# A change to a kernel

A Trainium2 kernel in raw Bass. Each change is traced through the code before it is run; then its result is given, and at the end why.

## The inputs

The reference program's inputs, by name, type and shape:

~~~text
x: float32 [2, 2048, 512]
ctx_1024: float32 [2, 128, 512]
mask_BxS2_ik0: int32 [2, 128]
g_xattn: float32 [1]
g_ffn: float32 [1]
L0_xattn_w_q: float32 [512, 512]
L0_xattn_w_kv: float32 [512, 1024]
L0_xattn_w_proj: float32 [512, 512]
L0_xattn_b_proj: float32 [512]
L0_xattn_g_x: float32 [512]
L0_xattn_b_x: float32 [512]
L0_xattn_g_kv: float32 [512]
L0_xattn_b_kv: float32 [512]
L0_ffn_ln_gamma: float32 [512]
L0_ffn_ln_beta: float32 [512]
L0_ffn_fc1_q: int32 [512, 2048]
L0_ffn_fc1_scales: float32 [4, 2048]
L0_ffn_fc1_bias: float32 [2048]
L0_ffn_fc2_q: int32 [2048, 512]
L0_ffn_fc2_scales: float32 [16, 512]
L0_ffn_fc2_bias: float32 [512]
~~~

## The kernel

This version passes the check below. Parts that the changes do not touch are left out, as marked.

~~~python
from contextlib import ExitStack
import numpy as np
import concourse.bass as bass
from concourse import mybir
F32 = mybir.dt.float32
F32R = mybir.dt.float32r
F16 = mybir.dt.float16
BF16 = mybir.dt.bfloat16
I32 = mybir.dt.int32
ALU = mybir.AluOpType
ACT = mybir.ActivationFunctionType
AX = mybir.AxisListType
P = 128
HEAD = 32
HG = P // HEAD
CHUNK = 512
# ... lines 17 to 25 stand in the diff
        eng.wait_ge(semaphore, count)
def build(nc, x, ctx, mask, g_xattn, g_ffn, w_q, w_kv, w_proj, b_proj, g_x, b_x, g_kv, b_kv,
          ln_gamma, ln_beta, fc1_q, fc1_scales, fc1_bias, fc2_q, fc2_scales, fc2_bias, out):
    B, S, D = x.shape
    KEYS = ctx.shape[1]
    F = fc1_q.shape[1]
    KB = D // P
    FB = F // P
    TT = CHUNK // P
    NCHUNK = B * S // CHUNK
    SCALE = HEAD ** -0.5
    assert B == 2 and KEYS == P and KB == HG and FB % 4 == 0 and NCHUNK % 2 == 0
    rows = "b (c t p) d -> b c t p d"
    x_tiles = x.rearrange(rows, t=TT, p=P)
    out_chunks = out.rearrange("b (c t p) d -> b c p t d", t=TT, p=P)
# ... lines 41 to 46 left out
    with ExitStack() as whole:
# ... lines 48 to 51 left out
        gx_c, bx_c, gkv_c, bkv_c, lng_c, lnb_c = (cols[:, KB * n:KB * n + KB] for n in range(6))
        b1_c = cols[:, 6 * KB:6 * KB + FB]
        gates = sb("gates", [P, 2], F32)
        half_gate = sb("half_gate", [P, 1], F32)
# ... lines 56 to 67 left out
        maxima = [sb(f"maxima{n}", [P, TT, HG], F32) for n in range(2)]
        ffn_scales = sb("ffn_scales", [P, D], F32)
        most, w1_scale, w2_scale, y_scale, y_unscale, z_unscale = (
            ffn_scales[:, at:at + n] for at, n in ((0, 4), (4, 1), (5, 1), (6, 1), (7, 1), (8, 1)))
        inv_most, y_bound = ffn_scales[:, 9:12], ffn_scales[:, 12:13]
        h_gain, h_shift = ffn_scales[:, 16:16 + KB], ffn_scales[:, 16 + KB:16 + 2 * KB]
# ... lines 74 to 84 left out
        w1_loaded, w2_loaded = ([whole.enter_context(nc.semaphore(f"w{w}_loaded{n}")) for n in range(FB // GROUP)]
# ... lines 86 to 126 left out
        def weights(dve, w, n):
# ... lines 128 to 132 left out
            nc.vector.scalar_tensor_tensor(out=full, in0=integers, scalar=-128.0, in1=scales,
                                           op0=ALU.add, op1=ALU.mult).then_inc(w_ready, 1)
            after(dve, w_hi_ready, at + 1)
            nc.vector.scalar_tensor_tensor(out=lo, in0=full, scalar=(w1_scale, w2_scale)[w], in1=hi,
                                           op0=ALU.mult, op1=ALU.subtract).then_inc((w1_ready, w2_ready)[w], 1)
# ... lines 138 to 145 left out
        with ExitStack() as attn:
# ... lines 147 to 154 left out
            k_hi = ab("k_hi", [P, KB, B, HG, KEYS], F32R)
            k_pack = ab("k_pack", [P, HG, KB, B * KEYS], F32R)
            max_row = [ab(f"max_row{n}", [HG, CHUNK], F32R) for n in range(2)]
# ... lines 158 to 167 left out
def attention(nc, env):
    g = env.get
    eps, pause, pool_pause, x1_stored = g("eps"), g("pause"), g("pool_pause"), g("x1_stored")
    (wq_hi, wq_lo, wp_hi, wp_lo, k_hi, k_pack, v_parts, fill_col, scale16, bp_rows, max_row, ident, expo,
     gx_c, bx_c, gkv_c, bkv_c, x_chunks, x_tiles, x1_tiles, ctx, mask, cols, gates, half_gate, b2_rows) = (g(n) for n in (
         "wq_hi", "wq_lo", "wp_hi", "wp_lo", "k_hi", "k_pack", "v_parts", "fill_col", "scale16", "bp_rows",
         "max_row", "ident", "expo", "gx_c", "bx_c", "gkv_c", "bkv_c", "x_chunks", "x_tiles", "x1_tiles", "ctx", "mask",
         "cols", "gates", "half_gate", "b2_rows"))
    B, D, KB, FB, TT, KEYS, NCHUNK, SCALE = (g(n) for n in ("B", "D", "KB", "FB", "TT", "KEYS", "NCHUNK", "SCALE"))
    maxima, q_dram, all_ones = g("maxima"), g("q_dram"), g("all_ones")
    inv_most, y_bound = g("inv_most"), g("y_bound")
    most, w1_scale, w2_scale, y_scale, y_unscale, z_unscale, h_gain, h_shift, ht_hi, ht_lo = (g(n) for n in (
        "most", "w1_scale", "w2_scale", "y_scale", "y_unscale", "z_unscale", "h_gain", "h_shift", "ht_hi", "ht_lo"))
    (x_in, x_norm, xt_f, xt_hi, xt_lo, stats, mean_var, ln_a, ln_r1, ln_b, ln_c, ln_r2, ln_s2, ln_r, u_scale, lng_c, lnb_c,
     x1_chunks) = (g(n) for n in ("x_in", "x_norm", "xt_f", "xt_hi", "xt_lo", "stats", "mean_var", "ln_a", "ln_r1", "ln_b",
                                  "ln_c", "ln_r2", "ln_s2", "ln_r", "u_scale", "lng_c", "lnb_c", "x1_chunks"))
    vectors = [g(n) for n in ("g_x", "b_x", "g_kv", "b_kv", "ln_gamma", "ln_beta", "fc1_bias")]
    NV = 6 * KB + FB
    UNITS = NCHUNK * KB
    PER = 2 * KB
    LOOPS = UNITS // PER
    AHEAD = KB + 2
    FIRST, LAST = -2 * KB, UNITS + 6
    PACK = 3 * HEAD + 1
    with ExitStack() as scope:
# ... lines 193 to 198 left out
        q_pack = [sb(f"q_pack{n}", [P, HG, CHUNK], F32R) for n in range(2)]
# ... lines 200 to 220 left out
        p_f = [sb(f"p_f{n}", [P, CHUNK], F32) for n in range(HG)]
        p_hi = [sb(f"p_hi{n}", [P, CHUNK], F16) for n in range(HG)]
        p_lo = [sb(f"p_lo{n}", [P, CHUNK], F16) for n in range(HG)]
# ... lines 224 to 234 left out
        ps_s = [psum("ps_s0"), psum("ps_s1")]
# ... lines 236 to 239 left out
        ps_k, ps_v = [ps_s[0], ps_s[1], ps_den, ps_max[0]], [ps_o, ps_den]
# ... lines 241 to 251 left out
        scales_loaded, row_most_ready, most_turned, diagonal_ready, most_spread, most_ready, scales_ready = (sem(n) for n in (
            "scales_loaded", "row_most_ready", "most_turned", "diagonal_ready", "most_spread", "most_ready", "scales_ready"))
# ... lines 254 to 266 left out
        def real(i, k, n):
            return not isinstance(i, int) or 0 <= PER * i + k < n
# ... lines 269 to 272 left out
        def every_step(eng, step, setup):
            for k in range(FIRST, PER):
                if k in setup:
                    setup[k]()
                step(0, k)
            with eng.Fori(1, LOOPS - 1) as i:
                for k in range(PER):
                    step(i, k)
            for k in range(LAST - PER * (LOOPS - 1)):
                step(LOOPS - 1, k)
        def load_vectors(eng, which):
            for n in which:
                v, at = vectors[n], n * KB
                eng.dma_start(vec_rows[at:at + v.shape[0] // P, :], v.rearrange("(n p) -> n p", p=P)).then_inc(vec_loaded, 16)
        def x_rows(c):
            return x_in if c % 2 == 0 else x_norm
        def normal_rows(i, c):
            return x_rows(c) if real(i, KB * c, UNITS) else x_norm
        def in_tail(i, k):
            return isinstance(i, int) and PER * i + k >= UNITS - 3
        def lo_counts(i, k):
            v = PER * i + k
            more = max(0, v + 1 - (UNITS - 3)) if isinstance(i, int) else 0
            return HG // 2 * (v + 1 + more), HG // 2 * (v + 1 - more)
        def lo_taken(i, k, j):
            v = PER * i + k
            if in_tail(i, k):
                return p_lo_dve, lo_counts(i, k - 1)[0] + j + 1
            return p_lo_dve if j < HG // 2 else p_lo_pool, HG // 2 * v + j % (HG // 2) + 1
        def last_pair(i, k):
            return isinstance(i, int) and PER * i + k >= UNITS - 2
        def residual(i, k):
            return xt_f[k % 2][:, :] if last_pair(i, k) else x_res[k % 2][:, :]
        def proj_bank(i, k):
            return ps_qm if not real(i, k + KB, UNITS) and k % 2 else ps_xp
        block = scope.enter_context(nc.Block())
        @block.sync
        def _(sp):
# ... lines 311 to 320 left out
            def step(i, k):
# ... lines 322 to 328 left out
                if isinstance(i, int) and PER * i + tile == 0:
# ... lines 330 to 353 left out
            def pack_maxima(i, k):
# ... lines 355 to 357 left out
                for j in range(HG):
# ... lines 359 to 367 left out
            def pack_queries(i, k):
                v = PER * i + k
                after(sp, q_stored[k % 2], 16 * 2 * (before_in_slot(i, k) + 1))
                after(sp, s_done, HG * (v - 1))
                for n, part in enumerate((0, 1, 0)):
                    sp.dma_start(q_pack[k % 2][head_rows(n), :, :].bitcast(F32),
                                 q_dram[k % 2][part, :, :].rearrange("(j d) n -> d j n", j=HG)).then_inc(q_packed[k % 2], 16)
            def pack_keys():
                sp.wait_ge(k_top_ready, 1)
                for j in range(HG):
# ... lines 378 to 384 left out
                for j in range(HG):
# ... lines 386 to 404 left out
        def _(pe):
            def queries(i, k, blocks):
                v, c, m = PER * i + k, (k // KB) % 2, k % KB
                if 0 in blocks:
                    after(pe, xt_hi_ready, KB * (2 * i + k // KB + 1))
                    after(pe, xt_lo_ready, KB * (2 * i + k // KB + 1))
                    after(pe, q_lo_ready, v)
                block = slice(m * P, (m + 1) * P)
                last = split_product(nc, ps_qm[:, :], [(wq_hi[:, n, block], wq_lo[:, n, block]) for n in range(KB)],
                                     [(xt_hi[c][:, n, :], xt_lo[c][:, n, :]) for n in range(KB)], blocks)
                if KB - 1 in blocks:
                    last.then_inc(q_done, 1)
# ... lines 417 to 426 left out
            def turn_maxima(i, k):
                v = PER * i + k
                after(pe, max_taken, TT * (v + 1))
                for t in range(TT):
                    last = nc.tensor.transpose(ps_max[1][0:HG, t * P:(t + 1) * P], maxima[k % 2][:, t, :], ident[:, :])
                last.then_inc(max_turned, 1)
            def scores(i, k, j):
                v, b, m = PER * i + k, (k // KB) % 2, k % KB
                if j == 0:
                    if isinstance(i, int) and v == 0:
                        pe.wait_ge(v_scaled, 1)
                        pe.wait_ge(most_ready, 1)
                        pe.wait_ge(k_pack_loaded, 16 * 3 * HG)
                        pe.wait_ge(minus_ones, 1)
                    after(pe, q_packed[k % 2], 16 * 3 * (before_in_slot(i, k) + 1))
                    after(pe, max_packed[k % 2], 16 * HG * (before_in_slot(i, k) + 1))
                after(pe, p_hi_ready, HG * v + j - 1)
                nc.tensor.matmul(ps_s[j % 2][:, :], k_pack[0:PACK, j, m, b * KEYS:(b + 1) * KEYS], q_pack[k % 2][0:PACK, j, :],
                                 start=True, stop=True).then_inc(s_done, 1)
            def weighted_values(i, k):
                v, b, m = PER * i + k, (k // KB) % 2, k % KB
                after(pe, p_hi_ready, HG * (v + 1))
# ... lines 449 to 452 left out
                for n, (part, probs) in enumerate(terms):
                    for j in range(HG):
                        h = HG * m + j
                        nc.tensor.matmul(ps_o[HEAD * j:HEAD * (j + 1), :], part[:, b, h * HEAD:(h + 1) * HEAD], probs[j][:, :],
                                         start=(n == 0), stop=(n == len(terms) - 1))
                for n, probs in enumerate((p_hi, p_lo)):
                    for j in range(HG):
# ... lines 460 to 462 left out
            def turn_x(i, k):
                job, n = PER * i + k, k % KB
                after(pe, norm_ready, TT * (2 * i + k // KB + 1))
                after(pe, xt_f_ready, job)
                after(pe, x1_ready, job - AHEAD - 5)
                for t in range(TT):
                    last = nc.tensor.transpose(ps_xp[:, t * P:(t + 1) * P], normal_rows(i, k // KB)[:, t, n * P:(n + 1) * P],
                                               ident[:, :])
                last.then_inc(xt_turned, 1)
            def project(i, k, blocks):
# ... lines 473 to 475 left out
                after(pe, o_lo_ready, KB * chunk + max(blocks) + 1)
                if 0 in blocks:
                    after(pe, x1_ready, tile if real(i, k + KB - 1, UNITS) else tile - 1)
                    turned = tile + 5 + AHEAD + 1
                    after(pe, xt_f_ready, min(turned, UNITS + KB) if isinstance(i, int) else turned)
                tokens = slice(t * P, (t + 1) * P)
                last = split_product(nc, proj_bank(i, k)[:, :], [(o_hi[c][:, n, tokens], o_lo[c][:, n, tokens]) for n in range(KB)],
                                     [(wp_hi[:, n, :], wp_lo[:, n, :]) for n in range(KB)], blocks)
                if KB - 1 in blocks:
                    last.then_inc(proj_done, 1)
            def step(i, k):
                first, second = range(KB // 2), range(KB // 2, KB)
                if real(i, k + 1, UNITS):
                    scores_for_max(i, k + 1, (0, 1))
                if real(i, k + 2, UNITS):
# ... lines 491 to 499 stand in the diff
                if real(i, k + 1, UNITS):
                    turn_maxima(i, k + 1)
                if real(i, k, UNITS):
                    scores(i, k, 0)
                    scores(i, k, 1)
                if real(i, k - 5, UNITS) and not real(i, k - 5 + KB, UNITS):
                    if k % 2:
                        for blocks in (first, second):
# ... lines 508 to 517 stand in the diff
                    scores(i, k, 3)
            def turn_context():
                pe.wait_ge(ident_ready, 1)
                pe.wait_ge(vec_loaded, 16 * len(vectors))
                nc.tensor.transpose(ps_cols[:, 0:NV], vec_rows[:, :], ident[0:NV, 0:NV]).then_inc(vec_t, 1)
                pe.wait_ge(ctx_normed, 1)
                for k in range(KB):
                    if k >= 2:
                        pe.wait_ge(ctx_t_ready, k - 1)
                    for b in range(B):
                        last = nc.tensor.transpose(ps_ctx[k % 2][:, b * KEYS:(b + 1) * KEYS], ctx_sb[:, b, k * P:(k + 1) * P],
                                                   ident[:, :])
                    last.then_inc(ctx_turned, 1)
                pe.wait_ge(ctx_t_ready, KB)
            def keys(m):
# ... lines 533 to 550 left out
            def first_maxima():
                values()
                pe.wait_ge(row_most_ready, 1)
                nc.tensor.transpose(ps_s[1][0:4, 0:P], row_most[:, :], ident[:, :]).then_inc(most_turned, 1)
                pe.wait_ge(k_hi_loaded, 16 * HG)
            def first_scores():
                pe.wait_ge(v_bounded, 1)
                nc.tensor.matmul(ps_s[0][:, 0:1], all_ones[:, 0:P], v_bound[:, :], start=True, stop=True).then_inc(v_summed, 1)
                pe.wait_ge(diagonal_ready, 1)
                nc.tensor.matmul(ps_s[1][:, 0:4], all_ones[0:4, 0:P], diagonal[:, :], start=True, stop=True).then_inc(most_spread, 1)
# ... lines 561 to 569 left out
        def _(act):
# ... lines 571 to 575 left out
            def probabilities(i, k, j):
                v, b = PER * i + k, (k // KB) % 2
                if isinstance(i, int) and v == 0 and j == 0:
                    act.wait_ge(fill_ready, 1)
                    act.wait_ge(setup_over, 2)
                after(act, s_done, HG * v + j + 1)
                after(act, *lo_taken(i, k - 1, j))
                nc.scalar.activation(p_f[j][:, :], ps_s[j % 2][:, :], ACT.Exp, bias=fill_col[:, b:b + 1]).then_inc(p_f_ready, 1)
                after(act, pv_done, v)
                nc.scalar.activation(p_hi[j][:, :], ps_s[j % 2][:, :], ACT.Exp, bias=fill_col[:, b:b + 1]).then_inc(p_hi_ready, 1)
            def take_x(i, k):
                job, n = PER * i + k, k % KB
                gain, shift, hi = (gx_c, bx_c, xt_hi) if real(i, k, UNITS) else (h_gain, h_shift, ht_hi)
                if not real(i, k, UNITS):
                    act.wait_ge(scales_ready, 1)
                after(act, xt_turned, job + 1)
                after(act, q_done, KB * (2 * i + k // KB - 1))
                nc.scalar.activation(hi[k // KB % 2][:, n, :], ps_xp[:, :], ACT.Identity, bias=shift[:, n:n + 1],
                                     scale=gain[:, n:n + 1]).then_inc(xt_hi_ready, 1)
                after(act, xt_lo_ready, job - 1)
                nc.scalar.activation(xt_f[n % 2][:, :], ps_xp[:, :], ACT.Identity, bias=shift[:, n:n + 1],
                                     scale=gain[:, n:n + 1]).then_inc(xt_f_ready, 1)
            def take_maxima(i, k):
                v = PER * i + k
                after(act, max_turned, v + 1)
                after(act, max_packed[k % 2], 16 * HG * before_in_slot(i, k))
                nc.scalar.copy(max_row[k % 2][:, :], ps_max[1][0:HG, :]).then_inc(max_row_ready, 1)
            def outputs_hi(i, k):
                v, c, m = PER * i + k, (k // KB) % 2, k % KB
                after(act, o_f_ready, v + 1)
                if m == 0:
                    after(act, proj_done, KB * (2 * i + k // KB - 1))
                nc.scalar.copy(o_hi[c][:, m, :], o_f[k % 2][:, :]).then_inc(o_hi_ready, 1)
            def step(i, k):
                if real(i, k + 2, UNITS):
                    take_queries(i, k + 2)
                if real(i, k + AHEAD, UNITS + KB):
                    take_x(i, k + AHEAD)
                if real(i, k + 1, UNITS):
                    take_maxima(i, k + 1)
                if real(i, k, UNITS):
                    for j in range(HG):
                        probabilities(i, k, j)
                if real(i, k - 1, UNITS):
                    outputs_hi(i, k - 1)
                if isinstance(i, int):
                    last_steps(PER * i + k)
            def small_loads():
                load_vectors(act, range(5, len(vectors)))
                act.dma_start(gates[:, 0:1], g("g_xattn").partition_broadcast(P)).then_inc(gate_loaded, 16)
                act.dma_start(gates[:, 1:2], g("g_ffn").partition_broadcast(P)).then_inc(gate_loaded, 16)
                act.dma_start(mask_rows[:, :], mask.rearrange("b k -> (b k)").partition_broadcast(P)).then_inc(mask_loaded, 16)
                act.dma_start(scales_all[:, 0, :], g("fc1_scales").rearrange("g (a c) -> (g a) c", c=FB * D // P)).then_inc(scales_loaded, 16)
                act.dma_start(scales_all[:, 1, :], g("fc2_scales").rearrange("g (a c) -> (g a) c", c=FB * D // P)).then_inc(scales_loaded, 16)
                for b in range(B):
                    act.dma_start(mask_col[:, b:b + 1], mask[b, :].rearrange("(k a) -> k a", a=1)).then_inc(mask_loaded, 16)
                act.wait_ge(gate_loaded, 32)
                nc.scalar.activation(gates[:, :], gates[:, :], ACT.Tanh).then_inc(tanh_ready, 1)
                act.wait_ge(tanh_ready, 1)
                nc.scalar.mul(half_gate[:, :], gates[:, 1:2], 0.5).then_inc(tanh_ready, 1)
# ... lines 636 to 643 left out
            def projection_weights():
# ... lines 645 to 650 left out
                nc.scalar.activation(b2_rows[:, :], b2_rows[:, :], ACT.Identity, scale=half_gate[:, :])
# ... lines 652 to 656 left out
            def last_steps(u):
# ... lines 658 to 660 left out
                if u == UNITS:
                    act.wait_ge(s_done, HG * UNITS)
# ... lines 663 to 669 left out
        def _(dve):
            def take_max(i, k, tiles):
                v = PER * i + k
                after(dve, max_turned, v - 1)
                for t in tiles:
                    after(dve, max_done, TT * v + t + 1)
                    nc.vector.reduce_max(maxima[k % 2][:, t, :], ps_max[t % 2][:, :].rearrange("p (j n) -> p j n", j=HG),
                                         AX.X).then_inc(max_taken, 1)
            def queries_lo(i, k):
# ... lines 679 to 681 left out
                nc.vector.scalar_tensor_tensor(out=q_lo[k % 2][:, :], in0=ps_qm[:, :], scalar=SCALE,
                                               in1=q_hi[k % 2][:, :].bitcast(F32), op0=ALU.mult, op1=ALU.subtract
# ... lines 684 to 693 left out
            def normalise(i, k):
# ... lines 695 to 698 left out
                nc.vector.tensor_tensor(o_f[k % 2][:, :], ps_o[:, :], inv_den[:, :], ALU.mult).then_inc(o_f_ready, 1)
            def probabilities_lo(i, k, j):
                v = PER * i + k
                if isinstance(i, int) and v == 0 and j == 0:
                    dve.wait_ge(setup_over, 2)
                after(dve, p_f_ready, HG * v + j + 1)
                after(dve, p_hi_ready, HG * v + j + 1)
# ... lines 706 to 713 left out
            def row_stats(i, c, tiles=range(TT)):
                if not real(i, KB * c, UNITS + KB):
                    return
                chunk = 2 * i + c
                after(dve, x_loaded[c % 2], 16 * (i + c // 2 + 1))
                for t in tiles:
                    nc.vector.bn_stats(stats[:, t, :], x_rows(c)[:, t, :]).then_inc(stats_some, 1)
                if TT - 1 not in tiles:
                    return
                after(dve, rstd_ready, chunk)
                after(dve, stats_some, TT * (chunk + 1))
                nc.vector.memset(pause[:, :], 0.0)
                for t in range(TT):
                    last = nc.vector.bn_aggr(mean_var[:, t, :], stats[:, t, :])
                last.then_inc(stats_ready, 1)
            def normalise_rows(i, c, tiles=range(TT)):
                chunk = 2 * i + c
                after(dve, rstd_ready, chunk + 1)
                after(dve, stats_ready, chunk + 1)
                if not real(i, KB * c, UNITS):
                    dve.wait_ge(xt_turned, UNITS)
                for t in tiles:
                    nc.vector.tensor_scalar(normal_rows(i, c)[:, t, :], x_rows(c)[:, t, :], mean_var[:, t, 0:1], ln_r[:, t:t + 1],
                                            ALU.subtract, ALU.mult).then_inc(norm_ready, 1)
# ... lines 738 to 744 stand in the diff
                if k % KB == 1 and spread:
                    normalise_rows(i, c, range(TT // 2 + half, TT // 2 + half + 1))
                if k % KB == 1 and not spread and real(i, KB * c, UNITS + KB) and half == 1:
                    normalise_rows(i, c)
            def step(i, k):
                if real(i, k + 1, UNITS):
                    take_max(i, k + 1, (0, 1))
                if real(i, k - 6, UNITS):
                    add_residual(i, k - 6)
                if real(i, k + 1, UNITS):
                    take_max(i, k + 1, (2, 3))
                if k == FIRST:
                    row_stats(i, 0)
# ... lines 758 to 763 stand in the diff
                if real(i, k, UNITS):
                    probabilities_lo(i, k, 0)
                    probabilities_lo(i, k, 1)
                if real(i, k - 1, UNITS):
                    normalise(i, k - 1)
                if real(i, k, UNITS) and in_tail(i, k):
                    probabilities_lo(i, k, 2)
                    probabilities_lo(i, k, 3)
                if isinstance(i, int):
                    last_steps(PER * i + k)
            done = [0]
            def link(ins):
                done[0] += 1
                ins.then_inc(dve_step, 1)
                dve.wait_ge(dve_step, done[0])
            def context_rows():
# ... lines 780 to 783 left out
                link(last)
# ... lines 785 to 788 left out
                for b in range(B):
                    last = nc.vector.tensor_scalar(ctx_sb[:, b, :], ctx_sb[:, b, :], ctx_mv[:, b, 0:1], ctx_r[:, b:b + 1],
                                                   ALU.subtract, ALU.mult)
# ... lines 792 to 794 left out
            def masks():
                dve.wait_ge(mask_loaded, 16 * (1 + B))
                nc.vector.tensor_scalar(masked[:, :], mask_rows[:, :], 0.0, None, ALU.is_equal)
                link(nc.vector.tensor_scalar(valid[:, :], mask_rows[:, :], 0.0, None, ALU.not_equal))
                link(nc.vector.reduce_sum(n_valid[:, :], valid[:, :].rearrange("p (b k) -> p b k", b=B), AX.X))
                nc.vector.tensor_scalar(some_valid[:, :], n_valid[:, :], 1.0, None, ALU.min)
                link(nc.vector.tensor_scalar(divisor[:, :], n_valid[:, :], 1.0, None, ALU.max))
                link(nc.vector.reciprocal(inv_divisor[:, :], divisor[:, :]))
                link(nc.vector.tensor_scalar(fill_a[:, :], mask_col[:, :], 0.0, FILL, ALU.is_equal, ALU.mult))
                nc.vector.tensor_tensor(fill_col[:, :], fill_a[:, :], some_valid[:, :], ALU.mult).then_inc(fill_ready, 1)
            def scale_maxima():
                dve.wait_ge(scales_loaded, 32)
                dve.wait_ge(cols_ready, 1)
                nc.vector.reduce_max(row_most[:, 0:1], cols[:, 4 * KB:6 * KB], AX.X, apply_absolute_value=True)
                for n in range(2):
                    nc.vector.reduce_max(row_most[:, 1 + n:2 + n], scales_all[:, n, :], AX.X, apply_absolute_value=True)
                nc.vector.reduce_max(row_most[:, 3:4], cols[:, 6 * KB:NV], AX.X, apply_absolute_value=True).then_inc(row_most_ready, 1)
            def scale_maximum():
# ... lines 813 to 836 stand in the diff
                nc.vector.tensor_tensor(wq_lo[:, half, :], wq_raw[:, half, :], wq_hi[:, half, :].bitcast(F32),
                                        ALU.subtract).then_inc(wq_lo_ready, 1)
                for m in range(KB):
                    dve.wait_ge(k_done, m + 1)
                    last = nc.vector.tensor_tensor(k_full[:, m, :], ps_k[m][:, 0:B * KEYS], valid[:, :], ALU.mult)
                    last.then_inc(k_taken, 1)
            def key_means():
                dve.wait_ge(k_taken, KB)
                link(nc.vector.reduce_sum(k_sum[:, :, :], k_full[:, :, :].rearrange("p m (b k) -> p m b k", b=B), AX.X))
                for b in range(B):
                    last = nc.vector.tensor_scalar(k_mean[:, :, b], k_sum[:, :, b], inv_divisor[:, b:b + 1], None, ALU.mult)
                link(last)
                for m in range(KB):
                    for b in range(B):
                        keys = slice(b * KEYS, (b + 1) * KEYS)
                        last = nc.vector.scalar_tensor_tensor(
                            out=k_full[:, m, keys], in0=masked[:, keys], scalar=k_mean[:, m, b:b + 1],
                            in1=k_full[:, m, keys], op0=ALU.mult, op1=ALU.add)
                link(last)
                nc.vector.tensor_copy(k_top[:, :, :], k_full[:, :, :]).then_inc(k_top_ready, 1)
                dve.wait_ge(k_top_ready, 1)
                nc.vector.tensor_tensor(k_rest[:, :, :], k_full[:, :, :], k_top[:, :, :].bitcast(F32), ALU.subtract).then_inc(k_rest_ready, 1)
            def value_bound():
                for b in range(B):
                    dve.wait_ge(v_done, b + 1)
                    last = nc.vector.reduce_max(v_most[:, b:b + 1], ps_v[b][:, :], AX.X, apply_absolute_value=True)
# ... lines 863 to 888 stand in the diff
                tile = PER * i + k
                if last_pair(i, k):
                    pool.wait_ge(last_res_loaded[k % 2], 16)
                else:
                    after(pool, res_loaded[k % 2], 8 * (tile - k % 2) + 16)
                nc.gpsimd.tensor_tensor(residual(i, k), residual(i, k), bp_rows[:, :], ALU.add).then_inc(res_biased, 1)
            def outputs_lo(i, k):
                v, c, m = PER * i + k, (k // KB) % 2, k % KB
                after(pool, o_hi_ready, v + 1)
                if m == 0:
                    after(pool, proj_done, KB * (2 * i + k // KB - 1))
                nc.gpsimd.tensor_tensor(o_lo[c][:, m, :], o_f[k % 2][:, :], o_hi[c][:, m, :].bitcast(F32),
                                        ALU.subtract).then_inc(o_lo_ready, 1)
            def x_lo(i, k):
                c, n, chunk = k // KB, k % KB, 2 * i + k // KB
# ... lines 904 to 911 left out
            def probabilities_lo(i, k, j):
                v = PER * i + k
                if isinstance(i, int) and v == 0 and j == 2:
                    pool.wait_ge(setup_over, 2)
                after(pool, p_f_ready, HG * v + j + 1)
                after(pool, p_hi_ready, HG * v + j + 1)
                nc.gpsimd.tensor_tensor(p_lo[j][:, :], p_f[j][:, :], p_hi[j][:, :], ALU.subtract).then_inc(p_lo_pool, 1)
            def row_scales(i, c):
                if not real(i, KB * c, UNITS + KB):
                    return
                chunk = 2 * i + c
                after(pool, stats_ready, chunk + 1)
                after(pool, norm_ready, TT * chunk)
                var = mean_var[:, :, 1]
                nc.gpsimd.tensor_tensor(ln_a[:, :], var, eps[:, :], ALU.add).then_inc(ln_step, 1)
                after(pool, ln_step, 6 * chunk + 1)
                nc.gpsimd.tensor_tensor(ln_r1[:, :], ln_a[:, :], expo[:, 0, :], ALU.pow).then_inc(ln_step, 1)
                after(pool, ln_step, 6 * chunk + 2)
                nc.gpsimd.tensor_tensor(ln_b[:, :], var, ln_r1[:, :], ALU.mult).then_inc(ln_step, 1)
                after(pool, ln_step, 6 * chunk + 3)
                nc.gpsimd.tensor_tensor(ln_c[:, :], ln_b[:, :], ln_r1[:, :], ALU.mult).then_inc(ln_step, 1)
                after(pool, ln_step, 6 * chunk + 4)
                nc.gpsimd.tensor_tensor(ln_a[:, :], ln_c[:, :], eps[:, :], ALU.add).then_inc(ln_step, 1)
                after(pool, ln_step, 6 * chunk + 5)
                nc.gpsimd.tensor_tensor(ln_r2[:, :], ln_a[:, :], expo[:, 0, :], ALU.pow).then_inc(ln_step, 1)
                after(pool, ln_step, 6 * chunk + 6)
                nc.gpsimd.tensor_tensor(ln_r[:, :], ln_r1[:, :], ln_r2[:, :], ALU.mult).then_inc(rstd_ready, 1)
            def sum_scales():
                pool.wait_ge(tanh_ready, 2)
                nc.gpsimd.tensor_tensor(ln_s2[:, :], ln_a[:, :], expo[:, 1, :], ALU.pow).then_inc(ln_step, 1)
                pool.wait_ge(ln_step, 6 * NCHUNK + 7)
                nc.gpsimd.tensor_tensor(u_scale[:, :], ln_s2[:, :], gates[:, 1:2].to_broadcast([P, TT]), ALU.mult)
            def step(i, k):
                if real(i, k + AHEAD, UNITS + KB):
                    x_lo(i, k + AHEAD)
                if real(i, k - 5, UNITS):
# ... lines 948 to 960 stand in the diff
            def link(ins):
                done[0] += 1
                ins.then_inc(pool_step, 1)
                pool.wait_ge(pool_step, done[0])
            def constants():
                link(nc.gpsimd.memset(ident[:, :], 0.0))
                nc.gpsimd.affine_select(out=ident[:, :], in_=ident[:, :], compare_op=ALU.not_equal, fill=1.0, base=0,
                                        pattern=[[-1, P]], channel_multiplier=1).then_inc(ident_ready, 1)
                nc.gpsimd.memset(all_ones[:, :], 1.0)
                nc.gpsimd.memset(expo[:, 1, :], 0.5)
                nc.gpsimd.memset(eps[:, :], EPS)
                link(nc.gpsimd.memset(expo[:, 0, :], -0.5))
                nc.gpsimd.memset(k_pack[3 * HEAD:PACK, :, :, :].bitcast(F32), -1.0).then_inc(minus_ones, 1)
                pool.wait_ge(minus_ones, 1)
                pool.wait_ge(ctx_stats, 1)
                link(nc.gpsimd.tensor_scalar(var_eps[:, :], ctx_mv[:, :, 1], EPS, None, ALU.add))
# ... lines 977 to 982 left out
            def second_scales():
                row_scales(0, 1)
# ... lines 985 to 996 left out
def feed_forward(nc, env):
    g = env.get
    eps, pause, act_pause = g("eps"), g("pause"), g("act_pause")
    w1_loaded, w2_loaded, y_scale, y_unscale, z_unscale, lng_c, lnb_c = (g(n) for n in (
        "w1_loaded", "w2_loaded", "y_scale", "y_unscale", "z_unscale", "h_gain", "h_shift"))
    (gates, half_gate, expo, b2_rows, ident, b1_c, x1_chunks, out_chunks, load_w1, load_w2) = (g(n) for n in (
         "gates", "half_gate", "expo", "b2_rows", "ident", "b1_c", "x1_chunks", "out_chunks", "load_w1", "load_w2"))
# ... lines 1004 to 1010 left out
    D, KB, FB, TT, NCHUNK, GROUP = (g(n) for n in ("D", "KB", "FB", "TT", "NCHUNK", "GROUP"))
    LAG = 2
    PER = 2 * FB
    STEPS = NCHUNK * FB
    LOOPS = STEPS // PER
    with ExitStack() as scope:
# ... lines 1017 to 1025 left out
        (stats_some, stats_ready, ln_step, scales_ready, norm_ready, sum_ready, base_ready, h_turned, h_f_ready,
# ... lines 1027 to 1038 left out
        def real(i, k):
            return not isinstance(i, int) or 0 <= PER * i + k < STEPS
# ... lines 1041 to 1044 left out
        def _(sp):
            def step(i, k):
                c, f = k // FB, k % FB
                if isinstance(i, int) and i == 0 and k == -2:
# ... lines 1049 to 1052 left out
                if isinstance(i, int) and i == 0 and k == LOAD + 1:
# ... lines 1054 to 1057 left out
                if isinstance(i, int) and i == 0 and k == LOAD + 4:
                    sp.wait_ge(w2_ready, 4)
                    load_w2(sp, 3)
                if f == LOAD and real(i, FB * (c + 1)):
                    chunk = 2 * i + c + 1
                    if isinstance(i, int) and i == 0 and c == 0:
# ... lines 1064 to 1087 left out
        def _(pe):
            def hidden(i, k):
                s, c, f = PER * i + k, (k // FB) % 2, k % FB
                if isinstance(i, int) and i == 0 and k < FB:
# ... lines 1092 to 1099 left out
            def sums(i, k):
                s, f = PER * i + k, k % FB
                if isinstance(i, int) and i == 0 and k < FB:
# ... lines 1103 to 1134 left out
        def _(act):
            def step(i, k):
# ... lines 1137 to 1143 left out
                if isinstance(i, int) and i == 0 and k in w_steps and k >= 0:
                    weights_hi(act, *w_steps[k])
                if TURN <= k % FB < TURN + KB and real(i, FB * (k // FB + 1)):
# ... lines 1147 to 1151 left out
                    nc.scalar.activation(ht_f[n % 2][:, :], ps_h[n % 2][:, :], ACT.Identity, bias=lnb_c[:, n:n + 1],
                                         scale=lng_c[:, n:n + 1]).then_inc(h_f_ready, 1)
            nc.scalar.activation(act_pause[:, :], half_gate[:, :], ACT.Silu)
            every_step(act, step)
        @block.vector
        def _(dve):
            def split_hidden(i, k):
                s, f = PER * i + k, k % FB
                if isinstance(i, int) and s == 0:
# ... lines 1161 to 1164 left out
                nc.vector.tensor_scalar(y_hi[f % 4][:, :], y_f[f % 2][:, :], y_scale, None, ALU.mult).then_inc(y_hi_ready, 1)
                after(dve, y_hi_ready, s + 1)
                nc.vector.scalar_tensor_tensor(out=y_lo[f % 4][:, :], in0=y_f[f % 2][:, :], scalar=y_scale, in1=y_hi[f % 4][:, :],
                                               op0=ALU.mult, op1=ALU.subtract).then_inc(y_lo_ready, 1)
# ... lines 1169 to 1176 left out
            def take_sums(i, c):
                chunk = 2 * i + c
                after(dve, base_ready, TT * (chunk + 1))
                for t in range(TT):
# ... lines 1181 to 1185 left out
                    nc.vector.scalar_tensor_tensor(out=out_t, in0=ps_z[t][:, :], scalar=z_unscale, in1=out_t,
                                                   op0=ALU.mult, op1=ALU.add).then_inc(out_ready, 1)
            def step(i, k):
# ... lines 1189 to 1193 left out
                if isinstance(i, int) and i == 0 and k in w_steps and k >= 0:
# ... lines 1195 to 1198 left out
                if f == STATS:
# ... lines 1200 to 1203 left out
                    after(dve, scales_ready, chunk - 1)
# ... lines 1205 to 1209 left out
                if f == NORM:
                    after(dve, scales_ready, chunk)
                    after(dve, h_turned, KB * (chunk - 1))
                    after(dve, sum_ready, TT * chunk)
                    for t in range(TT):
                        nc.vector.tensor_scalar(x1_norm[:, t, :], x1[b][:, t, :], mean_var[:, t, 0:1], ln_r[:, t:t + 1],
                                                ALU.subtract, ALU.mult).then_inc(norm_ready, 1)
                if TURN <= f < TURN + KB:
                    split_h(i, c + 1, f - TURN)
                if f == BASE:
                    for t in range(TT):
                        after(dve, norm_ready, TT * (chunk - 1) + t + 1)
                        nc.vector.scalar_tensor_tensor(out=x1[b][:, t, :], in0=x1_norm[:, t, :], scalar=u_scale[:, t:t + 1],
                                                       in1=x1[b][:, t, :], op0=ALU.mult, op1=ALU.add).then_inc(sum_ready, 1)
            every_step(dve, step)
        @block.gpsimd
        def _(pool):
            def step(i, k):
# ... lines 1228 to 1231 left out
                if f == SCALES:
# ... lines 1233 to 1241 left out
                    nc.gpsimd.tensor_tensor(ln_b[:, :], var, ln_r1[:, :], ALU.mult).then_inc(ln_step, 1)
                    after(pool, ln_step, steps + 3)
                    nc.gpsimd.tensor_tensor(ln_c[:, :], ln_b[:, :], ln_r1[:, :], ALU.mult).then_inc(ln_step, 1)
# ... lines 1245 to 1250 left out
                    nc.gpsimd.tensor_tensor(u_scale[:, :], ln_s2[:, :], gates[:, 1:2].to_broadcast([P, TT]), ALU.mult)
                    nc.gpsimd.tensor_tensor(ln_r[:, :], ln_r1[:, :], ln_r2[:, :], ALU.mult).then_inc(scales_ready, 1)
# ... lines 1253 to 1274 left out
~~~

## The check

Each version is built for the chip and then run in the instruction-level simulator with its race detector on. The run must end, and the outputs must be finite and agree with the reference within bounds. A version can fail by a data race, a semaphore race, a deadlock, NaN or inf, wrong values, a read of memory that it has not written, or a refusal by the build. The simulator fills memory that was never written with NaN and refuses most reads of bytes that still belong to an earlier tile.

## Change 1, to the kernel above

~~~diff
--- before.py
+++ after.py
@@ -17,9 +17,9 @@
 EPS = 1e-5
 FILL = -1e9
 V_RANGE = 16384.0
-W_RANGE = 0.125
+W_RANGE = 2.0 ** -8
 H_RANGE = 356.0
-Y_RANGE = 32768.0
+Y_RANGE = 256.0
 Y_BOUND = 131072.0
 def after(eng, semaphore, count):
     if not isinstance(count, int) or count > 0:
@@ -491,9 +491,10 @@
                     queries(i, k + 2, first)
                 if real(i, k + 1, UNITS):
                     scores_for_max(i, k + 1, (2, 3))
-                if real(i, k + 2, UNITS):
+                unprojected = isinstance(i, int) and 0 <= PER * i + k < 5
+                if real(i, k + 2, UNITS) and not unprojected:
                     queries(i, k + 2, second)
-                if real(i, k + AHEAD, UNITS + KB):
+                if real(i, k + AHEAD, UNITS + KB) and not unprojected:
                     turn_x(i, k + AHEAD)
                 if real(i, k - 1, UNITS):
                     weighted_values(i, k - 1)
@@ -508,10 +509,14 @@
                             project(i, k - 5, blocks)
                             project(i, k - 4, blocks)
                     return
+                if unprojected:
+                    queries(i, k + 2, second)
                 if real(i, k - 5, UNITS):
                     project(i, k - 5, first)
                 if real(i, k, UNITS):
                     scores(i, k, 2)
+                if unprojected:
+                    turn_x(i, k + AHEAD)
                 if real(i, k - 5, UNITS):
                     project(i, k - 5, second)
                 if real(i, k, UNITS):
@@ -738,7 +743,11 @@
             def rows_in_step(i, k, half):
                 c = k // KB + 2
                 spread = not isinstance(i, int) or 2 * i + c >= 2 and real(i, KB * c, UNITS)
-                if k % KB == 3 and (not isinstance(i, int) or 2 * i + c + 1 >= 2):
+                if isinstance(i, int) and PER * i + k in (0, 1):
+                    if half == 1:
+                        row_stats(0, 2) if k == 0 else normalise_rows(0, 2)
+                    return
+                if k % KB == 3 and (not isinstance(i, int) or 2 * i + c + 1 > 2):
                     row_stats(i, c + 1, range(TT // 2 * half, TT // 2 * (half + 1)))
                 if k % KB == 0 and spread and half == 1:
                     normalise_rows(i, c, range(TT // 2))
@@ -758,6 +767,8 @@
                 rows_in_step(i, k, 0)
                 if real(i, k + 2, UNITS):
                     queries_lo(i, k + 2)
+                if isinstance(i, int) and PER * i + k == 0:
+                    value_rest()
                 rows_in_step(i, k, 1)
                 if real(i, k - 1, UNITS):
                     invert_sums(i, k - 1)
@@ -813,24 +824,28 @@
                 dve.wait_ge(most_turned, 1)
                 link(nc.vector.reduce_max(top[:, :], ps_s[1][0:4, 0:P], AX.X))
                 nc.vector.tensor_scalar(diagonal[:, :], ident[0:4, 0:4], top[:, :], None, ALU.mult).then_inc(diagonal_ready, 1)
-            def ffn_numbers():
+            def weight_scales():
                 dve.wait_ge(most_ready, 1)
                 link(nc.vector.tensor_scalar(most, most, 1e-30, None, ALU.max))
                 link(nc.vector.reciprocal(inv_most[:, 0:3], most[:, 0:3]))
                 nc.vector.tensor_scalar(w1_scale, inv_most[:, 1:2], W_RANGE, None, ALU.mult)
                 nc.vector.tensor_scalar(w2_scale, inv_most[:, 2:3], W_RANGE, None, ALU.mult)
-                nc.vector.tensor_scalar(h_gain, lng_c, inv_most[:, 0:1], H_RANGE, ALU.mult, ALU.mult)
-                nc.vector.tensor_scalar(h_shift, lnb_c, inv_most[:, 0:1], H_RANGE, ALU.mult, ALU.mult)
                 link(nc.vector.tensor_tensor(y_unscale, most[:, 0:1], most[:, 1:2], ALU.mult))
+            def hidden_bound():
                 link(nc.vector.scalar_tensor_tensor(out=y_bound, in0=y_unscale, scalar=Y_BOUND, in1=most[:, 3:4],
                                                     op0=ALU.mult, op1=ALU.add))
                 link(nc.vector.tensor_scalar(y_unscale, y_unscale, 1.0 / (W_RANGE * H_RANGE), None, ALU.mult))
+                link(nc.vector.tensor_scalar(y_bound, y_bound, 1e-30, None, ALU.max))
                 link(nc.vector.reciprocal(y_scale, y_bound))
+            def hidden_scales():
                 link(nc.vector.tensor_scalar(y_scale, y_scale, Y_RANGE, None, ALU.mult))
                 link(nc.vector.tensor_tensor(z_unscale, y_bound, most[:, 2:3], ALU.mult))
                 dve.wait_ge(tanh_ready, 2)
-                nc.vector.tensor_scalar(z_unscale, z_unscale, half_gate[:, :], 1.0 / (W_RANGE * Y_RANGE),
-                                        ALU.mult, ALU.mult).then_inc(scales_ready, 1)
+                nc.vector.tensor_scalar(z_unscale, z_unscale, half_gate[:, :], 1.0 / (W_RANGE * Y_RANGE), ALU.mult, ALU.mult)
+            def row_gain():
+                nc.vector.tensor_scalar(h_gain, lng_c, inv_most[:, 0:1], H_RANGE, ALU.mult, ALU.mult)
+            def row_shift():
+                nc.vector.tensor_scalar(h_shift, lnb_c, inv_most[:, 0:1], H_RANGE, ALU.mult, ALU.mult).then_inc(scales_ready, 1)
             def key_parts():
                 dve.wait_ge(wq_hi_ready, 1)
                 half = slice(0, KB // 2)
@@ -863,26 +878,27 @@
                 link(last)
                 link(nc.vector.tensor_tensor(v_bound[:, :], v_most[:, 0:1], v_most[:, 1:2], ALU.add))
                 nc.vector.tensor_scalar(v_bound[:, :], v_bound[:, :], 1e-30, None, ALU.max).then_inc(v_bounded, 1)
-            def value_parts():
+            def value_scale():
                 dve.wait_ge(v_summed, 1)
                 link(nc.vector.reciprocal(v_bound[:, :], ps_s[0][:, 0:1]))
                 link(nc.vector.tensor_scalar(scale16[:, :], all_ones[:, 0:HEAD], v_bound[:, :], V_RANGE, ALU.mult, ALU.mult))
                 nc.vector.tensor_copy(v_scale[:, :], scale16[:, 0:1]).then_inc(v_scaled, 1)
+                dve.wait_ge(most_spread, 1)
+                nc.vector.tensor_copy(most, ps_s[1][:, 0:4]).then_inc(most_ready, 1)
+            def value_rest():
                 dve.wait_ge(v_scaled, 1)
                 for b in range(B):
                     dve.wait_ge(v_first, b + 1)
                     last = nc.vector.scalar_tensor_tensor(out=v_parts[1][:, b, :], in0=ps_v[b][:, :], scalar=v_scale[:, :],
                                                           in1=v_parts[0][:, b, :], op0=ALU.mult, op1=ALU.subtract)
                 last.then_inc(v_ready, 1)
-                dve.wait_ge(most_spread, 1)
-                nc.vector.tensor_copy(most, ps_s[1][:, 0:4]).then_inc(most_ready, 1)
                 nc.vector.memset(pause[:, :], 0.0).then_inc(setup_over, 1)
             def last_steps(u):
                 if u in (UNITS + 1, UNITS + 3):
                     dve.wait_ge(proj_done, UNITS - KB)
                     g("weights")(dve, 0, (u - UNITS) // 2)
             every_step(dve, step, {-8: context_rows, -7: lambda: [masks(), scale_maxima()], -4: lambda: [key_parts(), row_stats(0, 1), key_means()], -1: lambda: [value_bound(), scale_maximum()],
-                              0: value_parts, 6: ffn_numbers})
+                              0: value_scale, 2: weight_scales, 3: hidden_bound, 4: hidden_scales, 5: row_gain, 6: row_shift})
         @block.gpsimd
         def _(pool):
             def bias_residual(i, k):
@@ -948,13 +964,15 @@
                     bias_residual(i, k - 5)
                 if k == FIRST:
                     row_scales(i, 0)
-                if k % KB == 3 and (not isinstance(i, int) or 2 * i + k // KB + 3 >= 2):
+                if k % KB == 3 and (not isinstance(i, int) or 2 * i + k // KB + 3 > 2):
                     row_scales(i, k // KB + 3)
                 if real(i, k, UNITS) and not in_tail(i, k):
                     probabilities_lo(i, k, 2)
                     probabilities_lo(i, k, 3)
                 if real(i, k - 1, UNITS):
                     outputs_lo(i, k - 1)
+                if isinstance(i, int) and PER * i + k == 0:
+                    row_scales(0, 2)
                 if isinstance(i, int) and PER * i + k == UNITS:
                     sum_scales()
             done = [0]
~~~

### Trace

1. The hunks in order.
   - W_RANGE becomes 2^-8 and Y_RANGE becomes 256.
   - PE `step`: for units 0 to 4, `queries(i, k + 2, second)` moves behind `scores` 0 and 1, and `turn_x(i, k + AHEAD)` moves behind `scores(i, k, 2)`. This touches ps_qm, ps_xp, q_done and xt_turned.
   - DVE `rows_in_step`: chunk 2's statistics move to step 0 and its normalisation to step 1 (stats, mean_var, x_in, stats_ready, norm_ready).
   - DVE `step`: `value_rest()` is called at step 0 between `queries_lo` and the second `rows_in_step`.
   - `ffn_numbers` splits into five setup functions at k = 2 to 6, with a clamp on y_bound; scales_ready moves to `row_shift`.
   - `value_parts` splits into `value_scale` (v_scaled, most_ready) and `value_rest` (v_ready, setup_over).
   - Pool `step`: chunk 2's `row_scales` moves to the end of step 0.

2. Constants. `KB == HG` and HG = 128/32 give KB = 4, so PER = 8, AHEAD = 6 and FIRST = -8. Both range constants enter a scale and its inverse: `w1_scale` takes W_RANGE, and `y_unscale` takes 1.0 / (W_RANGE * H_RANGE). `y_scale` takes Y_RANGE, and `z_unscale` takes 1.0 / (W_RANGE * Y_RANGE). The algebra stays consistent. The accuracy of the split weight parts depends on dtypes declared in left-out lines, so it is not judged here.

3. PE `step(0, 0)` after the change. `unprojected` is true, because i = 0 is an int and 0 <= 0 < 5. `real(0, -5, UNITS)` is false, so neither the early return nor `project` runs. `weighted_values(0, -1)` is not real either. The later part of the queue is `turn_maxima(0, 1)`, `scores(0, 0, 0)`, `scores(0, 0, 1)`, `queries(0, 2, second)`, `scores(0, 0, 2)`, `turn_x(0, 6)`, `scores(0, 0, 3)`.

4. Can the moved `queries(0, 2, second)` starve anyone ahead of scores 0 and 1? Those scores wait on v_scaled and most_ready, which `value_scale` raises before DVE enters step 0. Its inputs v_summed and most_spread come from `first_scores`. The waits `after(pe, p_hi_ready, HG * v + j - 1)` have counts -1 and 0 for j = 0 and 1, and `after` emits nothing for these. The k_pack, q_packed and max_packed waits concern unit 0, whose queries and maxima belong to earlier steps. So scores 0 and 1 can go. The second half of unit 2's query then raises q_done to 3, which is what ACT and DVE need for unit 2. The moved query alone closes no cycle.

5. Can `value_rest` run in DVE step 0? Before it come `take_max(0, 1, ...)`, fed by PE work ahead of the scores, and `queries_lo(0, 2)`, fed by q_done 3 and the high part from `take_queries(0, 2)`, which stands first in ACT's step. Some of those waits are in left-out lines. `rows_in_step(0, 0, 0)` now returns without work. `value_rest` waits on v_scaled and v_first, neither of which needs a probability by its name, though the writer of v_first is left out. The other setup_over increment is left out too. Suppose setup_over does reach 2 here.

6. Now ACT `step(0, 0)`, which no hunk alters. Its printed order is `take_queries(i, k + 2)`, `take_x(i, k + AHEAD)`, `take_maxima(i, k + 1)`, then `probabilities(i, k, j)` for j = 0 to 3. `real(0, 6, UNITS + KB)` holds, so `take_x(0, 6)` is emitted before any probability. Its wait is `after(act, xt_turned, job + 1)` with job = 6, so xt_turned must be at least 7.

7. Who brings xt_turned to 7? `turn_x` ends with `last.then_inc(xt_turned, 1)`. PE calls it with k + 6, first for job 0 at k = -6 and then one job a step. After step -1 the jobs 0 to 5 are done and xt_turned is 6. Job 6 belongs to PE step 0, where the early call is guarded by `not unprojected` and skipped. The only remaining call stands after `scores(i, k, 2)`.

8. What does `scores(0, 0, 2)` wait for? `after(pe, p_hi_ready, HG * v + j - 1)` gives 4 * 0 + 2 - 1 = 1, an int above 0, so PE waits. The printed increment of p_hi_ready is the second activation of `probabilities`. Count 1 is `probabilities(0, 0, 0)`, which frees ps_s[0] for j = 2.

9. The cycle closes.
   - PE holds at `scores(0, 0, 2)` for p_hi_ready >= 1.
   - ACT would give it in `probabilities(0, 0, 0)`, but holds earlier at `take_x(0, 6)` for xt_turned >= 7.
   - PE would give that in `turn_x(0, 6)`, which stands behind the blocked score in its own stream.

   The Trainium skill's architecture page gives each engine its own instruction stream and program counter, synchronised only through semaphores. Its PSUM page calls the ACT queue strict FIFO, and its TensorE page keeps matmuls in program order with only LDWEIGHTS pulled ahead. A transpose is a matmul there, so it cannot pass the score, and ACT's Exp cannot pass its Identity. No timing resolves this.

10. Was it open before the change? The old order put `turn_x(0, 6)` ahead of every score of step 0, so xt_turned reached 7 with no need of a probability. The move creates the cycle; the unchanged ACT order completes it.

11. Does anything fail earlier? `value_scale` reads ps_s[1] into `most` after most_spread, and PE's score 1 into ps_s[1] comes after `pe.wait_ge(most_ready, 1)`, so that read is ordered. `value_rest` is defined later in the same function than `step`, but `every_step` is called after both, so the name exists. Its operands are the old ones, now read later: ps_o and ps_den are next needed by `weighted_values(0, 0)` in PE step 1, beyond the block.

12. The remaining places, briefly. At k = -1, c + 1 = 2 now fails `> 2` on DVE and Pool alike, so chunk 2's statistics and scales are emitted once each, at step 0. `row_stats(0, 2)` follows `value_rest`, so its waits cannot hold setup_over back. The setup functions at k = 2 to 6 lie past the block. The first `take_x` needing scales_ready is for a job >= UNITS, after `row_shift`; the links between the split functions keep their order, and `hidden_scales` leaves z_unscale's last write to same-queue order and a later semaphore.

13. Weighing. The PE and ACT cycle in step 0 is fixed by printed lines with whole-number counts (xt_turned 6 against 7, p_hi_ready 0 against 1). It is certain on every schedule and is met before the split scales or the new ranges matter. The forecast is a deadlock in the first unit.

Verdict before the run: it deadlocks (chance of passing: 3 in 100).

### Result

The version deadlocked.

~~~text
DeadlockException: Deadlock detected!
simulate(): machine quiescent with 11 timeline(s) still parked — deadlock:
  Core 0: PE waits for ACT, ACT waits for PE.
  The program has branches, so an instruction said to be still to come may never run.
  Core 0: PE is stuck at I-877 (Matmult, kernel.py:444): p_hi_ready (Sem192) is 0 and must be >= 1. ACT I-3216 (Activation, kernel.py:590) would add 1, but comes 5 instructions after I-3207, where ACT is stuck; 95 more instructions would add to it.
  Core 0: ACT is stuck at I-3207 (Activation, kernel.py:598): xt_turned (Sem179) is 6 and must be >= 7. PE I-883 (Matmult, kernel.py:469) would add 1, but comes 5 instructions after I-877, where PE is stuck; 21 more instructions would add to it.
  Core 0: SP is stuck at I-113 (DMACopy, kernel.py:359): max_row_ready (Sem189) is 1 and must be >= 2. ACT I-3211 (TensorCopy, kernel.py:607) would add 1, but comes 2 instructions after I-3207, where ACT is stuck; 22 more instructions would add to it.
  Core 0: DVE is stuck at I-4358 (Ev
~~~

## Trying a fix

Step 9 found it: PE parks at p_hi_ready 0 of 1, ACT at xt_turned 6 of 7. Steps 1 to 4 repeat the inversion. Moving ACT's `take_x` between probabilities 1 and 2 matches the delayed `turn_x` and keeps the change's order on PE.

~~~diff
--- before.py
+++ after.py
@@ -615,5 +615,6 @@
                 if real(i, k + 2, UNITS):
                     take_queries(i, k + 2)
-                if real(i, k + AHEAD, UNITS + KB):
+                unprojected = isinstance(i, int) and 0 <= PER * i + k < 5
+                if real(i, k + AHEAD, UNITS + KB) and not unprojected:
                     take_x(i, k + AHEAD)
                 if real(i, k + 1, UNITS):
@@ -621,4 +622,6 @@
                 if real(i, k, UNITS):
                     for j in range(HG):
+                        if unprojected and j == HG // 2:
+                            take_x(i, k + AHEAD)
                         probabilities(i, k, j)
                 if real(i, k - 1, UNITS):
~~~

Probability 0 now precedes `take_x`, so score 2 and then `turn_x` can run in steps 0 to 4. Job order and all counts stay. Pool receives x later but before its step's low probabilities. `normalise_rows(0, 2)` in step 1 needs only Pool's step 0. The remaining risks are left-out waits, the other setup_over increment, and accuracy under the smaller ranges, which the deadlock hid. Chance of passing: 77 in 100.

The patched version passed the check.

The pass confirms that the cycle is gone with both new ranges in place; the patched version was not run on a chip. The patch cures the fault and keeps the change's PE order. It gives up `take_x` ahead of probabilities 0 and 1 in units 0 to 4. The forecast's "needs only Pool's step 0" is false: `after(dve, stats_ready, chunk + 1)` also needs DVE's own statistics. The accuracy of the ranges was not tested alone.

## Why change 1 failed

A producer and the engine that consumes it must agree in order: nothing that the producer's stream puts ahead of it may need work that the consumer puts behind its wait. The rule comes from the code's semaphores and from the Trainium skill's account of separate engine streams. Before the change, the place of `turn_x` ahead of its step's scores gave that agreement. A chip should hang too: the skill's hang page lists unsatisfiable semaphore waits as a cause of hangs. No run on a chip is shown.

The trace in hindsight. Step 9 decided it, with the counts of steps 7 and 8. Step 4's finding, that the moved query alone closes no cycle, fits the message: PE had passed scores 0 and 1 and the moved query. The patched version keeps that query where the change put it, and passes. Step 5 rested on left-out writers of v_first and setup_over, and supposed that setup_over reaches 2; the pass bears that out, since probabilities wait for it. Step 2 left the accuracy of the new ranges open. The patched version keeps both constants and passed, so they stay within this check's bounds. No second fault showed.

To carry over. When a change moves a producing instruction later in one engine's stream, check each wait it now stands behind: if the engine that satisfies that wait first waits, earlier in its own order, for the moved instruction's increment, directly or through other engines, the engines deadlock.
